# A change to a kernel

A Trainium2 kernel in raw Bass. Each change is traced through the code before it is run; then its result is given, and at the end why.

## The inputs

From the reference program:

~~~python
kernel_name = 'mk_decoder_preln_d1_seqx_r8_3b52e6'
~~~

The reference program's inputs, by name, type and shape:

~~~text
x: float32 [16, 64, 256]
ctx_512: float32 [16, 64, 64]
L0_attn_wq_codes: float32 [256, 2048]
L0_attn_wq_scales: float32 [8, 2048]
L0_attn_bq: float32 [2048]
L0_attn_wk_codes: float32 [256, 2048]
L0_attn_wk_scales: float32 [8, 2048]
L0_attn_bk: float32 [2048]
L0_attn_wv_codes: float32 [256, 2048]
L0_attn_wv_scales: float32 [8, 2048]
L0_attn_bv: float32 [2048]
L0_attn_wo_codes: float32 [2048, 256]
L0_attn_wo_scales: float32 [64, 256]
L0_attn_bo: float32 [256]
L0_xattn_Wq: float32 [2048, 256]
L0_xattn_w_kc_q: float32 [16, 128, 192]
L0_xattn_w_kc_kv: float32 [16, 128, 64]
L0_xattn_W_qr: float32 [16, 192, 64]
L0_xattn_W_kr: float32 [16, 64, 64]
L0_xattn_Wo: float32 [256, 2048]
L0_ffn_Wg: float32 [16, 256]
L0_ffn_W1: float32 [16, 176, 256]
L0_ffn_W3: float32 [16, 176, 256]
L0_ffn_W2: float32 [16, 256, 176]
L0_ffn_Ws1: float32 [352, 256]
L0_ffn_Ws3: float32 [352, 256]
L0_ffn_Ws2: float32 [256, 352]
~~~

## The kernel

This version passes the check below. Parts that the changes do not touch are left out, as marked.

~~~python
from contextlib import ExitStack
import concourse.bass as bass
from concourse import mybir
F = mybir.dt.float32
R = mybir.dt.float32r
ALU = mybir.AluOpType
ACT = mybir.ActivationFunctionType
AX = mybir.AxisListType.X
NT = 8
NH = 16
NU = 18
INV_SQRT_D = 128.0 ** -0.5
NE = 16
NB = 47
NF = NE
# ... lines 16 to 27 left out
BY_TANH = 8
DIRECT = 4
RINGED = (6, 2)
BLOCKS_OF = [min(NF + 4 * t + 3, NB - DIRECT) for t in range(NT)]
# ... lines 32 to 38 stand in the diff
        if s + 2 < NB:
# ... lines 40 to 70 stand in the diff
        ("values", 0, 2), ("outs", 0, 0), ("parts", 0, 2), ("weights_qk", 2, None), ("v", 1, 2),
        ("values", 0, 3), ("norm", 0, (4, 5)), ("v_out", 1, 2), ("parts", 0, 3), ("v", 1, 3), ("v_out", 1, 3),
        ("scales", 2, 1), ("scales", 2, 2), ("outs", 0, 1), ("scores", 1), ("weights_v", 2),
        ("center", 0, (4, 5)), ("context_turn",), ("outs", 0, 2), ("probs", 1), ("qk", 2, 0), ("exp", 1),
        ("qk", 2, 1), ("qk", 2, 2), ("qk", 2, 3), ("turn", 1, 0), ("v", 2, 0), ("turn", 1, 1), ("values", 1, 0),
# ... lines 76 to 116 left out
def middle():
    yield from [
# ... lines 119 to 185 left out
        ("low", 13, 1), ("block_back", 10), ("block_hidden", 12), ("block_turn", 14), ("low", 14, 0),
        ("low", 14, 1), ("block_back", 11), ("block_down", 9), ("low", 15, 0), ("expert", 15), ("fetch", 19),
        ("block_back", 12), ("block_turn", 15), ("block_hidden", 13), ("block_down", 10), ("low", 15, 1),
        ("block_hidden", 14), ("block_down", 11), ("fetch", 20), ("block_down", 12), ("block_back", 13),
        ("block_turn", 16), ("fetch", 21), ("block_hidden", 15), ("block_down", 13), ("block_turn", 17),
# ... lines 191 to 205 stand in the diff
        yield from step
    yield ("finish",)
ORDER = list(stage_order())
# ... lines 209 to 221 left out
    def wait_ge(self, sem, n):
        if n > self.seen.get(sem.name, 0):
            self.eng.wait_ge(sem, n)
            self.seen[sem.name] = n
class Banks:
    def __init__(self, ap, sem):
        self.ap = [ap[:, 512 * b:512 * b + 512] for b in range(8)]
        self.full = [sem(f"bank{b}_full") for b in range(8)]
        self.drained = [sem(f"bank{b}_drained") for b in range(8)]
        self.turn, self.fills, self.slot = [0] * 8, [0] * 8, {}
        self.lent, self.second = {}, {}
    def place(self, b, *name, steps=1):
        self.turn[b] += 1
        self.fills[b] += steps
        self.slot[name] = b, self.turn[b], self.fills[b]
        return self.ap[b], self.turn[b] - 1
# ... lines 238 to 242 left out
    def two(self, *name):
        return self.slot[name][0], self.second[name]
    def of(self, *name):
        return self.ap[self.slot[name][0]]
# ... lines 247 to 249 left out
    def filled(self, *name):
        b, _, n = self.slot[name]
        return self.full[b], n
    def emptied(self, *name):
        b, n, _ = self.slot[name]
        return self.drained[b], n
    def drain(self, *name):
        return self.drained[self.slot[name][0]]
def b3(t2, c):
    return t2.rearrange("p (a c) -> p a c", c=c)
# ... lines 260 to 264 left out
def program(nc, x, codes, scl, woc, wos, bq, bk, bv, bo, tabs, cks, plan, empty, kvc, wqr, wkr, kckv, wot,
            wqx, kcq, wg, w13, w2, ex, out):
    with ExitStack() as ctx:
        def sem(name):
            return ctx.enter_context(nc.semaphore(name))
        def at(name, offset, shape, dt=F):
            return nc.alloc_sbuf_tensor_at(name, shape, dt, offset=offset)
        ofs = [(nc.sbuf_base + 31) // 32 * 32]
# ... lines 273 to 280 left out
        xs = keep("xs", [128, NT, 256])
        yv_at = ofs[0]
        xTh = keep("xTh", [128, 2, 1024], R)
        xTl = keep("xTl", [128, 2, 1024], R)
# ... lines 285 to 298 stand in the diff
        half = keep("half", [128, 1])
        eps = keep("eps", [128, 1])
        rst = keep("rst", [128, 4])
# ... lines 302 to 311 left out
        xh = keep("xh", [128, 4, 256])
        cst = keep("cst", [128, 221])
        bias_rows = [cksb[0:2, :, :].rearrange("p a s -> p (a s)"), cst[0:2, 0:128]]
        MF = ofs[0]
        raw = [at(f"raw{i}", MF + 12288 * i, [128, 3, 2, 512]) for i in range(2)]
# ... lines 317 to 319 left out
        W = at("W", R1, [128, 2, 3, 2048], R)
        Ah = at("Ah", R1, [128, 2, 2, 1536], R)
        Al = at("Al", R1 + 24576, [128, 2, 2, 1536], R)
        R2 = R1 + 49152
        R3 = R2 + 36864
# ... lines 325 to 342 left out
        def corner(k):
            def take(name, shape, dt=F):
                size = 4
                for d in shape[1:]:
                    size *= d
                size = (size + 31) // 32 * 32
                assert spare[2 * k] + size <= spare[2 * k + 1]
                spare[2 * k] += size
                return at(name, spare[2 * k] - size, shape, dt)
# ... lines 352 to 363 left out
        yv = [at(f"yv{i}", yv_at + 4096 * i, [128, 4, 256]) for i in range(4)]
        wo = at("wo", R2, [128, NH, 256], R)
        S2 = R2 + 16384
        sclB = at("sclB", S2, [128, 3, 2, 512])
        wor = at("wor", S2 + 12288, [128, 4, 256])
        wob = at("wob", S2 + 16384, [128, 4, 256])
# ... lines 370 to 391 left out
        PT = [at(f"PT{i}", R3 + 32768 + 2048 * i, [128, 512]) for i in range(2)]
        OTh = [at(f"OTh{i}", R3 + 36864 + 2048 * i, [128, 512], R) for i in range(2)]
        OTl = [at(f"OTl{i}", R3 + 40960 + 2048 * i, [128, 512], R) for i in range(2)]
        qP = [at("qP0", R3, [128, 8, 512]), at("qP1", R2 + 16896, [128, 8, 512])]
        tt = [at(f"tt{i}", R3 + 16384 + 2048 * i, [128, 512]) for i in range(4)]
# ... lines 397 to 405 stand in the diff
            size = 4 * shape[1]
            ring[0] += n * size
            assert ring[0] <= sm_end
# ... lines 409 to 422 left out
        rows_of = nc.dram_tensor("rows_of_experts", (SPARE + 128, ROW), F).ap()
        parts_of = nc.dram_tensor("parts_of_tokens", (4 * 1024, 256), F).ap()
        tri128 = cst[:, 0:128]
        late, thr, list_at, weight_at = cst[:, 128:128 + NL], cst[:, 160:168], cst[:, 168:169], cst[:, 169:170]
        dst_id = cst[:, 173:205].bitcast(i32)
        count16 = cst[:, 205:221]
# ... lines 429 to 440 stand in the diff
        d_ex = [sem(f"expert{i}_in") for i in range(NE)]
        d_scat = [sem(f"tile{t}_out") for t in range(NT)]
# ... lines 443 to 451 stand in the diff
        s_mx, s_exp, s_sum, s_rs = sem("row_max"), sem("exp"), sem("row_sum"), sem("row_inverse")
        s_pb, s_match = sem("probs"), sem("matches")
        s_ot_hi, s_outs, s_x2, s_xb = sem("ot_hi"), sem("outs"), sem("x2"), sem("x_bias")
        s_kvt, s_kv2 = sem("kv_turned"), sem("kv2")
# ... lines 456 to 464 left out
        s_bsl, s_bx_hi, s_bt_hi, s_one = (sem(n) for n in ("bsilu", "bx_hi", "bt_hi", "one"))
        s_sum4 = sem("sum4")
        s_sl, s_sl2, s_gt_hi, s_y = sem("silu"), sem("silu2"), sem("gt_hi"), sem("y")
# ... lines 468 to 478 stand in the diff
            return [b3(t[:, 512 * n:512 * n + 512], 64) for n in range(2)]
        def by_side(t):
            sides = t[:, :].rearrange("p (h a k) -> p a h k", a=2, h=8)
# ... lines 482 to 490 left out
        def tensor_program():
# ... lines 492 to 500 left out
            def take(*name, steps=1):
                b = ring.pop(0)
                ring.append(b)
                free(b)
                return b, ps.place(b, *name, steps=steps)[0]
            def warm(n):
# ... lines 507 to 516 stand in the diff
                g, hq = divmod(c, 4)
                for i in range(4):
                    te.wait_ge(*ps.emptied("xT", 0, 4 * g + i))
                te.wait_ge(*wqk(hq, h))
                for m in range(2):
                    b, ap = take("qk", c, h, m)
                    n = 0
                    for kt in range(2):
                        for xp in (xTh, xTl):
                            mm = pe.matmul(ap, W[:, kt, m, 512 * hq + 128 * h:512 * hq + 128 * h + 128],
                                           xp[:, kt, 512 * g:512 * g + 512], start=(n == 0), stop=(n == 3))
                            n += 1
                    mm.then_inc(ps.full[b], 1)
            def v(c, i):
# ... lines 531 to 536 stand in the diff
                    for xp in (xTh, xTl):
                        mm = pe.matmul(ap, xp[:, kt, 128 * t:128 * t + 128], W[:, kt, 2, 512 * hq:512 * hq + 512],
                                       start=(n == 0), stop=(n == 3))
                        n += 1
                mm.then_inc(ps.full[b], 1)
            def scores(c):
                for h in range(4):
                    for m in range(2):
                        te.wait_ge(*ps.emptied("qk", c, h, m))
# ... lines 546 to 567 left out
            def values(c, i):
# ... lines 569 to 574 left out
                else:
                    two = ring[0:2]
# ... lines 577 to 611 left out
            def bias():
# ... lines 613 to 674 left out
            def quarters(g, q, first):
                k, (n0, n1) = 12 * g + 3 * q, (("lat", g, 2 * q + n) for n in range(2))
                tiles = [rp[(k + i) % 6] for i in range(3)]
                parts = (((n0, 0, 0, 0), (n0, 0, 1, 1), (n1, 1, 2, 1), (n1, 1, 3, 2)) if first else
# ... lines 679 to 830 left out
            def piece(b, o, size):
                return EW[:, weights[b] + o:weights[b] + o + size] if b < NF else EW[:, bass.ds(weights[b] + o, size)]
            def block_hidden(b):
# ... lines 834 to 850 left out
            def block_back(b):
# ... lines 852 to 856 left out
                pe.transpose(ap[:, 128:256], bgg[b % 2][:, 128:256], ident[:, :]).then_inc(ps.full[4 + b % 2], 1)
            def block_down(b):
# ... lines 859 to 866 left out
                pe.matmul(ap[:, 0:256], hi[:, 128:256], piece(b, 2176, 256), start=False,
                          stop=True).then_inc(ps.full[6 + b % 2], 1)
            def direct(k):
                b = NB - DIRECT + k
                ap, free = ps.place(1, "direct", k)
                if k == 0:
                    te.wait_ge(ps.drained[1], free)
# ... lines 874 to 888 stand in the diff
                    "query_weights": query_weights, "rotate": rotate, "latents": latents,
                    "latents_end": latents_end,
# ... lines 891 to 893 left out
                    "block_turn": block_turn, "block_hidden": block_hidden, "block_back": block_back,
                    "block_down": block_down}
            for name, *where in ORDER:
                if name in part:
                    part[name](*where)
# ... lines 899 to 908 stand in the diff
                    sc_.wait_ge(*ps.filled("v", 3 + 4 * (t // 4), 3))
                if s == 2:
                    sc_.wait_ge(*ps.emptied("lat", t // 4, 7))
                act(xTh[:, :, 128 * t:128 * t + 128], b3(ps.of("xT", s, t)[:, 0:256], 128),
                    ACT.Copy).then_inc(s_xT_hi, 1)
            def qk(c, h):
                i = 4 * (c % 4) + h
                sc_.wait_ge(d_cst, 48)
                if c > 0:
                    sc_.wait_ge(*ps.filled("s", c - 1, 1))
                sc_.wait_ge(*ps.filled("qk", c, h, 0))
                act(qT[:, h, :], ps.of("qk", c, h, 0), ACT.Identity,
                    bias=bqs[:, i:i + 1]).then_inc(ps.drain("qk", c, h, 0), 1)
                if h < 3:
                    sc_.wait_ge(*ps.filled("qk", c, h, 1))
                    act(kT[:, h, :], ps.of("qk", c, h, 1), ACT.Identity,
                        bias=bks[:, i:i + 1]).then_inc(ps.drain("qk", c, h, 1), 1)
            def v_out(c, i):
                if i % 2 == 0:
# ... lines 928 to 930 left out
                    act(V[:, i, :], ps.of("v", c, i), ACT.Copy).then_inc(ps.drain("v", c, i), 1)
            def exp(c):
                for n in range(2):
                    sc_.wait_ge(*ps.emptied("s", c, n))
                    part_ = by_bank(sm)[n]
                    act(part_, part_, ACT.Exp, scale=INV_SQRT_D).then_inc(s_exp, 1)
            def turn(c, i):
                sc_.wait_ge(*ps.filled("turn", c, i))
                sc_.wait_ge(s_ptz, 2)
# ... lines 940 to 946 left out
                act(dst[64:128, :, 1:4:2, :], src[64:128], ACT.Copy).then_inc(ps.drain("turn", c, i), 1)
            def parts(c, i):
                sc_.wait_ge(*ps.filled("pv", c, i))
                sc_.wait_ge(s_outs, 4 * c + i - 1)
                for of, src in values_of(c, i):
# ... lines 952 to 957 stand in the diff
                        ACT.Copy).then_inc(ps.drain("kv", q), 1)
            def query_key_blocks():
                sc_.wait_ge(s_wv_pool, 3)
                for pair in range(2):
                    for odd in range(2):
                        sc_.wait_ge(*ps.filled("mb", 2 * pair + odd))
                        act(Mb[:, 2 * pair:2 * pair + 2, odd, :, :].rearrange("p q k c -> p q (k c)"),
                            b3(ps.of("mb", 2 * pair + odd), 256), ACT.Copy).then_inc(ps.drain("mb", 2 * pair + odd), 1)
            def out_blocks():
                for q in range(4):
                    sc_.wait_ge(*ps.filled("fb", q))
                    act(Fb[:, 2 * q:2 * q + 2, :], b3(ps.of("fb", q), 256), ACT.Copy).then_inc(ps.drain("fb", q), 1)
            def query_weights(m):
                for h in (2 * m, 2 * m + 1):
                    sc_.wait_ge(*ps.filled("aw", h))
                    sc_.wait_ge(*ps.filled("v", 7, 3))
                    act(Ah[:, :, :, 96 * h:96 * h + 96],
                        ps.of("aw", h)[:, 0:384].rearrange("p (k a d) -> p k a d", k=2, a=2),
                        ACT.Copy).then_inc(s_aw_hi, 1)
# ... lines 977 to 984 left out
            def cross_exp(t):
                for n in range(2):
                    sc_.wait_ge(*ps.emptied("cs", t, n))
                    part_ = by_side(sm_of(t))[n]
# ... lines 989 to 1005 left out
            def route(n, part):
                if part == 0:
                    some = GROUPS[n][1]
                    sc_.wait_ge(*ps.emptied("lg", n))
                    part_ = work[n > 0].ex_l[:, 0:some, :]
# ... lines 1011 to 1037 left out
            def hidden(t):
                for u in range(2):
# ... lines 1040 to 1042 left out
                    act(sl[t % 2][:, u, :], ps.of("h", t, u)[:, 0:176], ACT.Tanh if t < BY_TANH else ACT.Silu,
                        scale=0.5 if t < BY_TANH else 1.0).then_inc(s_sl, 1)
            def turn_hidden(t):
# ... lines 1046 to 1048 left out
                act(gTh[t % 2][:, :], ps.of("gt", t)[:, 0:384], ACT.Copy).then_inc(s_gt_hi, 1)
            def block_turn(b):
# ... lines 1051 to 1053 left out
                act(xgh[b % 2][:, :], ps.of("bx", b)[:, 0:256], ACT.Copy).then_inc(s_bx_hi, 1)
            def block_hidden(b):
# ... lines 1056 to 1059 left out
            def block_back(b):
# ... lines 1061 to 1063 left out
                act(bth[b % 2][:, :], ps.of("bt", b)[:, 0:256], ACT.Copy).then_inc(s_bt_hi, 1)
            def block_down(b):
                sc_.wait_ge(*ps.filled("by", b))
                if b >= 4:
# ... lines 1068 to 1074 stand in the diff
                    "split2": split2, "copies": copies, "expert_in": expert_in, "expert": expert, "hidden": hidden,
                    "turn_hidden": turn_hidden, "block_turn": block_turn, "block_hidden": block_hidden,
                    "block_back": block_back, "block_down": block_down}
            for name, *where in ORDER:
                if name in part:
                    part[name](*where)
        def vector_program():
            ve = Engine(nc.vector)
            tt_, ts_, red = nc.vector.tensor_tensor, nc.vector.tensor_scalar, nc.vector.tensor_reduce
            copy, stt = nc.vector.tensor_copy, nc.vector.scalar_tensor_tensor
            def norm(s, tiles):
# ... lines 1086 to 1092 stand in the diff
                        ve.wait_ge(*ps.emptied("co", t))
                    nc.vector.bn_stats(bst[:, t % 4, 0:6], xs[:, t, :]).then_inc(s_bn, 1)
# ... lines 1095 to 1100 stand in the diff
                    tt_(bst[:, t % 4, 7:8], bst[:, t % 4, 7:8], eps[:, :], ALU.add).then_inc(s_var, 1)
            def center(s, tiles):
# ... lines 1103 to 1108 stand in the diff
                    elif s > 0:
                        ve.wait_ge(*ps.filled("xT", s - 1, t + 4))
                    if s == 2 and t >= 4:
# ... lines 1112 to 1127 stand in the diff
                else:
                    ve.wait_ge(d_head_scl, 16)
                    part_ = sclB[:, 0:2, :, 256:512]
                nc.vector.stream_shuffle(part_, part_, [0] * 32).then_inc(s_scl, 1)
            def weights_qk(hq, h):
                if hq != 1:
                    return
# ... lines 1135 to 1148 stand in the diff
                    ve.wait_ge(d_cst, 48)
                    if c > 0:
                        ve.wait_ge(*ps.filled("s", c - 1, 1))
                    ve.wait_ge(*ps.filled("qk", c, h, 1))
                    ts_(kT[:, h, :], ps.of("qk", c, h, 1), bks[:, i:i + 1], None,
                        ALU.add).then_inc(ps.drain("qk", c, h, 1), 1)
            def v_out(c, i):
                if i % 2 == 1:
# ... lines 1157 to 1159 left out
                    copy(V[:, i, :], ps.of("v", c, i)).then_inc(ps.drain("v", c, i), 1)
            def less_max(k, to, *name):
                for n in range(2):
# ... lines 1163 to 1167 left out
                    tt_(m3, s3, m.unsqueeze(2).to_broadcast([128, 8, 64]),
                        ALU.subtract).then_inc(ps.drain(*name, n), 1)
            def scores(c):
# ... lines 1171 to 1189 left out
            def parts(c, i):
# ... lines 1191 to 1194 left out
            def bias():
# ... lines 1196 to 1282 left out
            def route(n, part):
                t0, some = GROUPS[n]
                r, a, k, w = 11 * n, slice(0, some), t0, work[n > 0]
                def wide(ap, size):
                    return ap.unsqueeze(2).to_broadcast([128, some, size])
# ... lines 1288 to 1401 left out
            def mix(t):
                for u in range(2):
                    b = ps.of("h", t, u)
                    part_ = sl[t % 2][:, u, :]
# ... lines 1406 to 1414 left out
            def turn_low(t):
                ve.wait_ge(s_gt_hi, t + 1)
                tt_(gTl[t % 2][:, :], ps.of("gt", t)[:, 0:384], f32(gTh[t % 2][:, :]),
                    ALU.subtract).then_inc(ps.drain("gt", t), 1)
            def add_shared(t):
                ve.wait_ge(*ps.filled("y", t))
                tt_(xs[:, t, :], ps.of("y", t)[:, 0:256], xs[:, t, :], ALU.add).then_inc(ps.drain("y", t), 1)
            def block_turn(b):
                ve.wait_ge(s_bx_hi, b + 1)
                tt_(xgl[b % 2][:, :], ps.of("bx", b)[:, 0:256], f32(xgh[b % 2][:, :]),
                    ALU.subtract).then_inc(ps.drain("bx", b), 1)
            def block_hidden(b):
# ... lines 1427 to 1429 left out
                tt_(bgg[b % 2][:, 0:176], bsl[b % 2][:, :], ps.of("bh", b)[:, 176:352],
                    ALU.mult).then_inc(ps.drain("bh", b), 1)
            def block_back(b):
                ve.wait_ge(s_bt_hi, b + 1)
                src, hi = ps.of("bt", b), bth[b % 2]
# ... lines 1435 to 1441 stand in the diff
                    tt_(y4[:, 0:2, :], y4[:, 0:2, :], y4[:, 2:4, :], ALU.add).then_inc(s_sum4, 1)
                elif piece == 1:
                    ve.wait_ge(s_sum4, n + 1)
                    tt_(xs[:, t, :], y4[:, 0, :], xs[:, t, :], ALU.add).then_inc(s_sum4, 1)
                else:
                    ve.wait_ge(s_sum4, n + 2)
                    tt_(xs[:, t, :], y4[:, 1, :], xs[:, t, :], ALU.add).then_inc(s_y, 1)
            def match(k):
# ... lines 1450 to 1452 left out
                if k >= 2:
                    ve.wait_ge(*ps.filled("direct", k - 2))
                ts_(row_token[:, k:k + 1], xg[b % NX][:, 256:257].bitcast(i32), 2, None,
                    ALU.arith_shift_right).then_inc(s_match, 1)
                ve.wait_ge(s_match, 3 * k + 1)
                copy(row_tokenf[:, k:k + 1], row_token[:, k:k + 1]).then_inc(s_match, 1)
                ve.wait_ge(s_match, 3 * k + 2)
# ... lines 1460 to 1467 stand in the diff
                    "cross_norm": cross_norm, "cross_out": cross_out, "pad": pad, "ready": ready, "route": route,
                    "dispatch": dispatch, "table": table, "low": low, "mix": mix, "turn_low": turn_low,
                    "add_shared": add_shared, "block_turn": block_turn,
                    "block_hidden": block_hidden, "block_back": block_back, "total": total}
            for name, *where in ORDER:
                if name in part:
                    part[name](*where)
# ... lines 1475 to 1496 stand in the diff
                    op = tt_(kvu[:, :, a:a + 32], kvr[:, :, b:b + 32],
                             cksb[:, 1, a:a + 32].unsqueeze(1).to_broadcast([128, 16, 32]), ALU.mult)
                op.then_inc(s_kvt, 1)
                po.wait_ge(s_kvt, 1)
                po.wait_ge(s_kvz, 1)
                for q in range(2):
# ... lines 1503 to 1510 stand in the diff
                if hq == 0 and h >= 2:
                    po.wait_ge(d_head, 16)
                po.wait_ge(d_raw[hq % 2][0], 16 * (hq // 2 + 1))
                po.wait_ge(s_scl, 1 if hq == 0 and h < 2 else wide(hq, 0))
                lo, hi = (0, 512) if h is None else (128 * h, 128 * h + 128)
                tt_(W[:, :, 0:2, 512 * hq + lo:512 * hq + hi],
                    raw[hq % 2][:, 0:2, :, lo:hi].rearrange("p m k c -> p k m c"),
                    sclB[:, 0:2, :, lo:hi].rearrange("p m k c -> p k m c"), ALU.mult).then_inc(s_wqk_pool, 1)
            def weights_v(hq):
                if hq < 1:
                    return
                po.wait_ge(d_raw[hq % 2][1], 16 * (hq // 2 + 1))
                po.wait_ge(s_scl, wide(hq, 1))
                tt_(W[:, :, 2:3, 512 * hq:512 * hq + 512], raw[hq % 2][:, 2:3, :, :].rearrange("p m k c -> p k m c"),
                    sclB[:, 2:3, :, :].rearrange("p m k c -> p k m c"),
                    ALU.mult).then_inc(s_wv_pool, 1)
            def weights_wo(hq):
                po.wait_ge(d_wor, 16 * (hq + 1))
                po.wait_ge(s_scl, wide(hq, 2))
                tt_(wo[:, 4 * hq:4 * hq + 4, :], wor[:, :, :], wob[:, :, :], ALU.mult).then_inc(s_wo_pool, 1)
# ... lines 1531 to 1557 left out
            def low(i, part=None):
# ... lines 1559 to 1561 left out
                po.wait_ge(s_ex_hi, i + 1)
                tt_(EW[:, o + 1216:o + 2432], exr[i][:, :], f32(EW[:, o:o + 1216]), ALU.subtract).then_inc(s_ex_pool, 1)
            def scatter(t, of=(0, 1, 2, 3)):
                n = [k for k, (t0, some) in enumerate(GROUPS) if t0 <= t < t0 + some][0]
                po.wait_ge(d_clear, 160)
                po.wait_ge(s_pos, n + 1)
                po.wait_ge(s_meta, 2 * sum(GROUPS[n]))
                po.wait_ge(s_copies, t + 1)
# ... lines 1570 to 1573 left out
            def block_down(b):
                if b >= NB - DIRECT:
                    return
                po.wait_ge(*ps.emptied("by", b))
# ... lines 1578 to 1584 stand in the diff
                if name in part:
                    part[name](*where)
        def sync_program():
            sp = Engine(nc.sync)
            dma = nc.sync.dma_start
            def scales_in(hq, k):
                to, of = ((sclB[0:128:32, 0:2, :, :], scl[hq][:, 0:2, :, :]), (sclB[0:128:32, 2:3, :, :], scl[hq][:, 2:3, :, :]),
# ... lines 1592 to 1621 stand in the diff
                if hq == 2:
                    dma(tab[:, :, :, :], tabs).then_inc(d_tab, 16)
                    dma(rowb[:, :], bo.partition_broadcast(128)).then_inc(d_tab, 16)
            def query_key_blocks():
                sp.wait_ge(*wo_(3))
                sp.wait_ge(*wv(3))
                dma(Mq[:, :, :], wqr).then_inc(d_mw, 16)
                dma(Mk[:, :, :], wkr).then_inc(d_mw, 16)
                sp.wait_ge(s_xb, 1)
                dma(cst[:, :], plan[:, 0:221]).then_inc(d_plan, 16)
            def out_blocks():
                sp.wait_ge(*ps.filled("mb", 3))
                dma(Fk[:, :, :], kckv).then_inc(d_fw, 16)
                dma(Fo[:, :, :], wot).then_inc(d_fw, 16)
                sp.wait_ge(*ps.filled("fb", 3))
                dma(wgr[:, :, :], wg).then_inc(d_fw, 16)
# ... lines 1638 to 1649 left out
            def clear(k):
                if k < 8:
                    part_ = rows_of[2048 * k:2048 * k + 2048, :].rearrange("(p j) c -> p (j c)", p=128)
# ... lines 1653 to 1671 left out
            def fetch(b):
                if b == 0:
                    for t in range(NT):
                        sp.wait_ge(d_scat[t], 64)
                    sp.wait_ge(*ps.filled("xT", 2, 7))
                if b == NX:
                    dma(token7[:, :], plan[:, 221:349]).then_inc(d_plan, 16)
                if b >= NX:
                    sp.wait_ge(d_yb[b % NX], 16 * (b // NX))
                if b < NF:
                    row = CAP * b
                    dma(xg[b % NX][:, :], rows_of[row:row + 128, :]).then_inc(d_xg[b % NX], 16)
                    return
                sp.wait_ge(*ps.emptied("table"))
# ... lines 1686 to 1688 left out
                dma(xg[b % NX][:, :], rows_of[bass.ds(row, 128), :]).then_inc(d_xg[b % NX], 16)
            def results(t):
                last = BLOCKS_OF[t] - 1
                for i in range(max(0, last + 1 - NX), last + 1):
                    sp.wait_ge(d_yb[i % NX], 16 * (i // NX + 1))
                if t < 4:
# ... lines 1695 to 1706 stand in the diff
            def finish():
                sp.wait_ge(d_out, 16 * STORES)
            load_first()
            part = {"load_w": load_w, "query_key_blocks": query_key_blocks, "out_blocks": out_blocks,
# ... lines 1711 to 1826 left out
~~~

## The check

Each version is built for the chip and then run in the instruction-level simulator with its race detector on. The run must end, and the outputs must be finite and agree with the reference within bounds. A version can fail by a data race, a semaphore race, a deadlock, NaN or inf, wrong values, a read of memory that it has not written, or a refusal by the build. The simulator fills memory that was never written with NaN and refuses most reads of bytes that still belong to an earlier tile.

## Change 1, to the kernel above

~~~diff
--- before.py
+++ after.py
@@ -32,7 +32,7 @@
 STORES = 5
 MIDDLE_TO = 16
 def block_order():
-    for s in range(MIDDLE_TO, NB - 1):
+    for s in range(MIDDLE_TO, NB + 2):
         step = []
         if s + AHEAD < NB:
             step += [("fetch", s + AHEAD)]
@@ -40,31 +40,33 @@
             step += [("block_turn", s + 2)]
         if s < NB:
             step += [("block_hidden", s)]
+        if s >= NB - DIRECT + 3:
+            step += [("direct", s - (NB - DIRECT + 3))]
         if 1 <= s <= NB:
             step += [("block_back", s - 1)]
         if s >= 2:
             step += [("block_down", s - 2)]
-        for t in range(NT - 2):
-            if s == BLOCKS_OF[t] + 3:
+        if s == NB + 1:
+            step += [("direct", DIRECT - 1)]
+        for t in range(NT - 1):
+            if s == min(BLOCKS_OF[t] + 3, NB + 1):
                 step += [("results", t)]
             for k in range(3):
                 if t < 6 and s == BLOCKS_OF[t] + 5 + k:
                     step += [("total", t, k)]
                     if k == 2 and t % 2 == 1:
                         step += [("store", t - 1, 2)]
-        for k in range(2):
+        if s == NB - 1:
+            step += [("results", 7)]
+        for k in range(DIRECT):
             if s == NB - DIRECT + k + 1:
                 step += [("match", k)]
         yield step
-    yield [("results", 6), ("results", 7), ("store", 4, 2)]
-    yield [("block_hidden", NB - 1), ("block_back", NB - 2), ("block_down", NB - 3), ("block_back", NB - 1)]
-    yield [("direct", 0), ("match", 2), ("block_down", NB - 2), ("direct", 1), ("match", 3), ("block_down", NB - 1)]
-    yield [("direct", 2), ("direct", 3), ("total", 5, 2)]
-    yield [("planes", 0), ("planes", 1)] + [("total", 6, k) for k in range(3)] + [("add_direct",)]
+    yield [("add_direct",)] + [("total", 6, k) for k in range(3)] + [("total", 7, k) for k in range(3)]
     yield [("store", 6, 1), ("store", 7, 1)]
 def rounds():
     yield from [
-        ("scales", 1, 1), ("weights_v", 1), ("scores", 0), ("load_w", 2), ("qk", 1, 0), ("qk", 1, 1),
+        ("scales", 1, 1), ("weights_v", 1), ("context",), ("scores", 0), ("load_w", 2), ("qk", 1, 0), ("qk", 1, 1),
         ("probs", 0), ("weights_wo", 1), ("exp", 0), ("qk", 1, 2), ("qk", 1, 3), ("turn", 0, 0), ("turn", 0, 1),
         ("v_out", 1, 0), ("scales", 1, 2), ("v", 1, 0), ("values", 0, 0), ("parts", 0, 0), ("turn", 0, 2),
         ("values", 0, 1), ("v", 1, 1), ("parts", 0, 1), ("v_out", 1, 1), ("turn", 0, 3), ("scales", 2, 0),
@@ -191,15 +193,15 @@
         ("block_back", 14),
     ]
 def stage_order():
-    yield from [("norm", 0, (0, 1, 2, 3)), ("scales", 0, 0, 0), ("center", 0, (0, 1, 2, 3)), ("warm", 30)]
-    yield from [("norm_turn", 0, t) for t in range(4)]
-    yield from [("scales", 0, 0, 1)] + [("weights_qk", 0, h) for h in range(4)]
-    yield from [("warm", 8), ("scales", 0, 1), ("weights_v", 0)]
-    yield from [("scales", 0, 2), ("context",), ("weights_wo", 0), ("load_w", 1)]
+    yield from [("warm", 12), ("spread",), ("norm", 0, (0, 1)), ("norm", 0, (2, 3)), ("clean",), ("center", 0, (0,)),
+                ("center", 0, (1,)), ("center", 0, (3,)), ("warm", 6), ("weights_v", 0), ("norm_turn", 0, 0),
+                ("warm", 4), ("norm_turn", 0, 1), ("center", 0, (2,)), ("warm", 4), ("v", 0, 0), ("scales", 0, 0, 0),
+                ("norm_turn", 0, 2), ("norm_turn", 0, 3), ("weights_qk", 0, 0), ("weights_qk", 0, 1), ("v", 0, 1),
+                ("v_out", 0, 0), ("v_out", 0, 1), ("scales", 0, 0, 1), ("v", 0, 2), ("v", 0, 3), ("v_out", 0, 2),
+                ("v_out", 0, 3), ("weights_qk", 0, 2), ("weights_qk", 0, 3), ("scales", 0, 2), ("load_w", 1),
+                ("scales", 1, 0), ("weights_wo", 0)]
     yield from [("qk", 0, h) for h in range(4)]
-    yield from [("scales", 1, 0), ("weights_qk", 1, None)]
-    for i in range(4):
-        yield from [("v", 0, i), ("v_out", 0, i)]
+    yield ("weights_qk", 1, None)
     yield from rounds()
     yield from middle()
     for step in block_order():
@@ -285,14 +287,17 @@
         ident = keep("ident", [128, 128])
         kv_at = ofs[0]
         kv1 = keep("kv1", [128, 16, 128])
+        sclB1 = at("sclB1", kv_at, [128, 2, 2, 512])
         kv2 = keep("kv2", [128, 16, 128])
         tab = keep("tab", [128, 3, 4, 64])
+        sclV = at("sclV", ofs[0], [4, 2, 512])
         sm = keep("sm", [128, 1024])
         sm_end = ofs[0]
         bqs = keep("bqs", [128, NH])
         bks = keep("bks", [128, NH])
         bvs = keep("bvs", [128, NH])
         cksb = keep("cksb", [128, 2, 64])
+        quarter = at("quarter", ofs[0], [4, 128])
         rowb = keep("rowb", [128, 256])
         bv2 = keep("bv2", [128, NH, 2], R)
         bst = keep("bst", [128, 4, 8])
@@ -397,9 +402,9 @@
         rp = [at(f"rp{i}", (R3 + 24576 if i < 3 else R2 - 12288) + 4096 * i, [128, 2, 512]) for i in range(6)]
         PX = at("PX", R3 + 36864, [128, 2, 8, 64])
         CT = at("CT", R3 + 40960, [128, 8, 128])
-        kvr = at("kvr", R3 + 32768, [128, 16, 64])
-        kvt = at("kvt", R3 + 36864, [128, 16, 64])
-        kvu = at("kvu", R3 + 40960, [128, 16, 64])
+        kvr = at("kvr", R2 + 8192, [128, 16, 64])
+        kvt = at("kvt", R2 + 12288, [128, 16, 64])
+        kvu = at("kvu", R3 + 28672, [128, 16, 64])
         assert R3 + 45056 <= nc.sbuf_usable_end
         ring = [kv_at]
         def turn_by_turn(name, n, shape, dt=F):
@@ -429,12 +434,13 @@
         psum = nc.alloc_psum_tensor("psum", [128, 4096], F)
         ps = Banks(psum, sem)
         s_ident, s_half, s_kvz, s_ptz = (sem(n) for n in ("ident", "half", "kv_zero", "pt_zero"))
-        d_x, d_cst, d_kvr = [sem("x0_in"), sem("x1_in")], sem("bias_in"), sem("kv_in")
+        d_x, d_cst, d_kvr = [sem("x01_in"), sem("x23_in"), sem("x47_in")], sem("bias_in"), sem("kv_in")
         d_tab, d_head, d_head_scl = sem("tables_in"), sem("codes0_heads23_in"), sem("scales0_heads23_in")
         s_clean, s_clean_pool = sem("scales_zero"), sem("scales_zero_by_pool")
         d_raw = [[sem(f"codes{i}_qk_in"), sem(f"codes{i}_v_in")] for i in range(2)]
         d_scl = [sem("scales_qk_in"), sem("scales_v_in"), sem("scales_wo_in")]
         s_scl = sem("scales_wide")
+        d_scl1, s_xh_act = sem("scales1_qk_in"), sem("xhat_by_act")
         d_wor = sem("wo_in")
         d_mw, d_fw, d_aw = sem("m_in"), sem("f_in"), [sem("aw0_in"), sem("aw1_in")]
         d_shared, d_plan, d_clear = sem("shared_in"), sem("plan_in"), sem("cleared")
@@ -443,9 +449,8 @@
         d_xg = [sem(f"block{i}_in") for i in range(NX)]
         d_yb = [sem(f"parts{i}_out") for i in range(NX)]
         d_yv = [sem(f"parts_in{i}") for i in range(4)]
-        d_yv7 = [d_yv[3], sem("parts_in7_late")]
         d_out = sem("stored")
-        s_wqk_dve, s_wv_dve = sem("wqk_by_dve"), sem("wv_by_dve")
+        s_wqk_dve = sem("wqk_by_dve")
         s_wqk_pool, s_wv_pool, s_wo_pool = sem("wqk_by_pool"), sem("wv_by_pool"), sem("wo_by_pool")
         s_bn, s_mv, s_var, s_rstd, s_xh, s_xT_hi = (sem(n) for n in ("bn", "mean_var", "var_eps", "rstd", "xhat",
                                                                      "xT_hi"))
@@ -468,11 +473,11 @@
         def wqk(hq, h):
             return (s_wqk_pool, 1 + h) if hq == 0 else (s_wqk_dve, 1) if hq == 1 else (s_wqk_pool, hq + 3)
         def wv(hq):
-            return (s_wv_dve, 1) if hq == 0 else (s_wv_pool, hq)
+            return ps.emptied("scales_v", 1) if hq == 0 else (s_wv_pool, hq)
         def wo_(hq):
             return s_wo_pool, hq + 1
         def wide(hq, k):
-            return 3 * hq + k + 2
+            return 3 * hq + k + 1 if hq > 0 else 3 if k == 2 else 2
         def sm_of(t):
             return sm2 if t in (4, 6) else sm
         def by_bank(t):
@@ -507,10 +512,19 @@
                 te.wait_ge(s_ident, 2)
                 for _ in range(n):
                     pe.transpose(ps.ap[7][:, 0:128], ident[:, :], ident[:, :])
+            def spread():
+                te.wait_ge(s_clean, 3)
+                te.wait_ge(d_scl[1], 16)
+                for kt in range(2):
+                    b, ap = take("scales_v", kt)
+                    pe.matmul(ap, quarter[:, :], sclV[:, kt, :], start=True, stop=True).then_inc(ps.full[b], 1)
             def norm_turn(s, t):
                 b, ap = take("xT", s, t)
                 te.wait_ge(s_ident, 2)
-                te.wait_ge(s_xh, 8 * s + t + 1)
+                if s == 0 and t in (1, 3):
+                    te.wait_ge(s_xh_act, t + 1)
+                else:
+                    te.wait_ge(s_xh, 8 * s + t + 1)
                 pe.transpose(ap[:, 0:128], xh[:, t % 4, 0:128], ident[:, :])
                 pe.transpose(ap[:, 128:256], xh[:, t % 4, 128:256], ident[:, :]).then_inc(ps.full[b], 1)
             def qk(c, h):
@@ -531,6 +545,7 @@
                 g, hq = divmod(c, 4)
                 t = 4 * g + i
                 te.wait_ge(*wv(hq))
+                te.wait_ge(*ps.emptied("xT", 0, t))
                 b, ap = take("v", c, i)
                 n = 0
                 for kt in range(2):
@@ -874,15 +889,8 @@
                 te.wait_ge(s_match, 3 * k + 3)
                 te.wait_ge(*ps.emptied("by", b))
                 pe.matmul(ap[:, 0:256], match_[k % 2][:, :], yb[b % 4][:, :], start=(k == 0),
-                          stop=False).then_inc(ps.full[1], 1)
-            def planes(piece):
-                te.wait_ge(d_yv7[piece], 16 * (2 - piece))
-                for k in (2 * piece, 2 * piece + 1):
-                    mm = pe.matmul(ps.ap[1][:, 0:256], ident[:, :], yv[3][:, k, :], start=False, stop=(k == 3))
-                if piece == 1:
-                    ps.place(1, "planes")
-                    mm.then_inc(ps.full[1], 1)
-            part = {"direct": direct, "planes": planes, "warm": warm, "norm_turn": norm_turn, "qk": qk, "v": v, "scores": scores, "turn": turn,
+                          stop=(k == DIRECT - 1)).then_inc(ps.full[1], 1)
+            part = {"direct": direct, "warm": warm, "spread": spread, "norm_turn": norm_turn, "qk": qk, "v": v, "scores": scores, "turn": turn,
                     "values": values, "outs": outs, "context_turn": context_turn, "bias": bias,
                     "bias_row": bias_row,
                     "query_key_blocks": query_key_blocks, "out_blocks": out_blocks,
@@ -899,10 +907,19 @@
         def scalar_program():
             sc_ = Engine(nc.scalar)
             act = nc.scalar.activation
+            nc.scalar.dma_start(sclV[:, :, :], scl[0][:, 2, :, :]).then_inc(d_scl[1], 16)
             sc_.wait_ge(s_clean, 1)
             nc.scalar.dma_start(sclB[0:128:32, 0:2, :, 0:256], scl[0][:, 0:2, :, 0:256]).then_inc(d_scl[0], 16)
             for dst, src in ((bqs[:, :], bq), (bks[:, :], bk), (bvs[:, :], bv)):
                 nc.scalar.dma_start(dst, src).then_inc(d_cst, 16)
+            def center(s, tiles):
+                for t in tiles:
+                    if s > 0 or t not in (1, 3):
+                        continue
+                    sc_.wait_ge(s_rstd, t + 1)
+                    act(xh[:, t, :], xs[:, t, :], ACT.Identity, bias=bst[:, t, 0:1]).then_inc(s_xh_act, 1)
+                    sc_.wait_ge(s_xh_act, t)
+                    act(xh[:, t, :], xh[:, t, :], ACT.Copy, scale=rst[:, t:t + 1]).then_inc(s_xh_act, 1)
             def norm_turn(s, t):
                 sc_.wait_ge(*ps.filled("xT", s, t))
                 if s == 1:
@@ -952,6 +969,7 @@
                     op = act(by_batch(OTh[i % 2][:, :])[of], src, ACT.Copy)
                 op.then_inc(s_ot_hi, 1)
             def context_turn():
+                sc_.wait_ge(s_wqk_dve, 1)
                 for q in range(4):
                     sc_.wait_ge(*ps.filled("kv", q))
                     act(kv1[:, 4 * q:4 * q + 4, :], b3(ps.of("kv", q), 128),
@@ -1068,7 +1086,7 @@
                     sc_.wait_ge(d_yb[(b - 4) % NX], 16 * ((b - 4) // NX + 1))
                 act(yb[b % 4][:, :], ps.of("by", b)[:, 0:256], ACT.Copy,
                     scale=xg[b % NX][:, 257:258]).then_inc(ps.drain("by", b), 1)
-            part = {"norm_turn": norm_turn, "qk": qk, "v_out": v_out, "exp": exp, "turn": turn, "parts": parts,
+            part = {"center": center, "norm_turn": norm_turn, "qk": qk, "v_out": v_out, "exp": exp, "turn": turn, "parts": parts,
                     "context_turn": context_turn, "query_key_blocks": query_key_blocks, "out_blocks": out_blocks,
                     "query_weights": query_weights, "latents_end": latents_end, "cross_exp": cross_exp,
                     "cross_turn": cross_turn, "cross_values": cross_values, "route": route, "split13": split13,
@@ -1086,7 +1104,7 @@
                 k = 8 * s + 1
                 for t in tiles:
                     if s == 0:
-                        ve.wait_ge(d_x[t // 4], 16)
+                        ve.wait_ge(d_x[min(t // 2, 2)], 16)
                     elif s == 1:
                         ve.wait_ge(s_x2, t + 1)
                     else:
@@ -1095,6 +1113,13 @@
                 for t in tiles:
                     ve.wait_ge(s_bn, k + t)
                     nc.vector.bn_aggr(bst[:, t % 4, 6:8], bst[:, t % 4, 0:6]).then_inc(s_mv, 1)
+                if s == 0 and tiles[0] < 4:
+                    t, two = tiles[0], slice(tiles[0], tiles[0] + 2)
+                    ve.wait_ge(s_mv, k + t + 1)
+                    ts_(bst[:, t + 1, 0:1], bst[:, t + 1, 6:7], -1.0, None, ALU.mult)
+                    ve.wait_ge(s_half, 2)
+                    tt_(bst[:, two, 7], bst[:, two, 7], eps[:, :].to_broadcast([128, 2]), ALU.add).then_inc(s_var, 2)
+                    return
                 for t in tiles:
                     ve.wait_ge(s_mv, k + t)
                     ve.wait_ge(s_half, 2)
@@ -1103,6 +1128,8 @@
                 k = 8 * s + 1
                 for t in tiles:
                     i = t % 4
+                    if s == 0 and t in (1, 3):
+                        continue
                     ve.wait_ge(s_rstd, k + t)
                     if t >= 4:
                         ve.wait_ge(*ps.filled("xT", s, t - 4))
@@ -1112,16 +1139,22 @@
                         ve.wait_ge(s_copies, t - 3)
                     stt(out=xh[:, i, :], in0=xs[:, t, :], scalar=bst[:, i, 6:7],
                         in1=rst[:, i:i + 1].to_broadcast([128, 256]), op0=ALU.subtract,
-                        op1=ALU.mult).then_inc(s_xh, 1)
+                        op1=ALU.mult).then_inc(s_xh, 2 if s == 0 and t in (0, 2) else 1)
             def norm_turn(s, t):
                 ve.wait_ge(s_xT_hi, 8 * s + t + 1)
                 tt_(xTl[:, :, 128 * t:128 * t + 128], b3(ps.of("xT", s, t)[:, 0:256], 128),
                     f32(xTh[:, :, 128 * t:128 * t + 128]), ALU.subtract).then_inc(ps.drain("xT", s, t), 1)
             nc.vector.memset(sclB[:, 0:2, :, 0:256], 0.0).then_inc(s_clean, 1)
+            nc.vector.memset(sclB1[:, 0:1, :, :], 0.0).then_inc(s_clean, 1)
+            ve.wait_ge(s_ident, 2)
+            copy(b3(quarter[:, :], 32), ident[0:4, 0:4].unsqueeze(2).to_broadcast([4, 4, 32])).then_inc(s_clean, 1)
             def scales(hq, k, piece=None):
                 part_ = (sclB[:, 0:2, :, :], sclB[:, 2:3, :, :], wob[:, :, :])[k]
-                if piece is None:
-                    ve.wait_ge(d_scl[k], 16 * (hq + 1))
+                if (hq, k) == (1, 0):
+                    ve.wait_ge(d_scl1, 16)
+                    part_ = sclB1[:, :, :, :]
+                elif piece is None:
+                    ve.wait_ge(d_scl[k], 16 * (hq + (k > 0)))
                 elif piece == 0:
                     ve.wait_ge(d_scl[0], 16)
                     part_ = sclB[:, 0:2, :, 0:256]
@@ -1135,14 +1168,15 @@
                 ve.wait_ge(d_raw[hq][0], 16)
                 ve.wait_ge(s_scl, wide(hq, 0))
                 tt_(W[:, :, 0:2, 512:1024], raw[1][:, 0:2, :, :].rearrange("p m k c -> p k m c"),
-                    sclB[:, 0:2, :, :].rearrange("p m k c -> p k m c"), ALU.mult).then_inc(s_wqk_dve, 1)
+                    sclB1[:, :, :, :].rearrange("p m k c -> p k m c"), ALU.mult).then_inc(s_wqk_dve, 1)
             def weights_v(hq):
                 if hq > 0:
                     return
                 ve.wait_ge(d_raw[0][1], 16)
-                ve.wait_ge(s_scl, wide(0, 1))
-                tt_(W[:, :, 2:3, 0:512], raw[0][:, 2:3, :, :].rearrange("p m k c -> p k m c"),
-                    sclB[:, 2:3, :, :].rearrange("p m k c -> p k m c"), ALU.mult).then_inc(s_wv_dve, 1)
+                for kt in range(2):
+                    ve.wait_ge(*ps.filled("scales_v", kt))
+                    tt_(W[:, kt, 2, 0:512], raw[0][:, 2, kt, :], ps.of("scales_v", kt),
+                        ALU.mult).then_inc(ps.drain("scales_v", kt), 1)
             def qk(c, h):
                 if h == 3:
                     i = 4 * (c % 4) + h
@@ -1435,7 +1469,7 @@
                 tt_(btl[b % 2][:, :], src[:, 0:128], f32(hi[:, 0:128]), ALU.subtract)
                 tt_(hi[64:128, 128:256], src[0:64, 128:256], f32(hi[0:64, 128:256]), ALU.subtract).then_inc(ps.drain("bt", b), 1)
             def total(t, piece):
-                y4, n = yv[t % 4], 2 * t
+                y4, n = yv[t % 4], 2 * t + (t >= 6)
                 if piece == 0:
                     ve.wait_ge(*ps.emptied("y", t))
                     ve.wait_ge(d_yv[t % 4], 16 * (t // 4 + 1))
@@ -1460,8 +1494,8 @@
                 ts_(match_[k % 2][:, :], token7[:, :], row_tokenf[:, k:k + 1], None, ALU.is_equal).then_inc(s_match, 1)
             def add_direct():
                 ve.wait_ge(*ps.emptied("y", 7))
-                ve.wait_ge(*ps.filled("planes"))
-                tt_(xs[:, 7, :], ps.ap[1][:, 0:256], xs[:, 7, :], ALU.add).then_inc(s_y, 1)
+                ve.wait_ge(*ps.filled("direct", DIRECT - 1))
+                tt_(xs[:, 7, :], ps.ap[1][:, 0:256], xs[:, 7, :], ALU.add).then_inc(s_sum4, 1)
             part = {"match": match, "add_direct": add_direct, "norm": norm, "center": center, "norm_turn": norm_turn, "scales": scales, "weights_qk": weights_qk,
                     "weights_v": weights_v, "qk": qk, "v_out": v_out, "scores": scores, "probs": probs, "parts": parts, "bias": bias, "bias_row": bias_row, "rows": rows,
                     "query_weights": query_weights, "rotate": rotate, "gate": gate, "cross_scores": cross_scores,
@@ -1475,22 +1509,31 @@
         def gpsimd_program():
             po = Engine(nc.gpsimd)
             tt_ = nc.gpsimd.tensor_tensor
-            nc.gpsimd.memset(sclB[:, 0:2, :, 256:512], 0.0).then_inc(s_clean_pool, 1)
             nc.gpsimd.memset(ident[:, :], 0.0).then_inc(s_ident, 1)
             po.wait_ge(s_ident, 1)
             nc.gpsimd.affine_select(out=ident[:, :], in_=ident[:, :], compare_op=ALU.not_equal, fill=1.0, base=0,
                                     pattern=[[-1, 128]], channel_multiplier=1).then_inc(s_ident, 1)
-            nc.gpsimd.memset(sclB[:, 2:3, :, :], 0.0).then_inc(s_clean_pool, 1)
-            nc.gpsimd.memset(wob[:, :, :], 0.0).then_inc(s_clean_pool, 1)
+            nc.gpsimd.memset(sclB[:, 0:2, :, 256:512], 0.0).then_inc(s_clean_pool, 1)
             nc.gpsimd.memset(half[:, :], -0.5).then_inc(s_half, 1)
             nc.gpsimd.memset(eps[:, :], 1e-5).then_inc(s_half, 1)
-            nc.gpsimd.memset(kv2[:, :, :], 0.0).then_inc(s_kvz, 1)
+            nc.gpsimd.memset(wob[:, :, :], 0.0).then_inc(s_clean_pool, 1)
+            nc.gpsimd.memset(sclB1[:, 1:2, :, :], 0.0).then_inc(s_clean_pool, 1)
+            def clean():
+                nc.gpsimd.memset(sclB[:, 2:3, :, :], 0.0).then_inc(s_clean_pool, 1)
+                for i in range(2):
+                    nc.gpsimd.memset(PT[i][:, :], 0.0).then_inc(s_ptz, 1)
             def norm(s, tiles):
                 po.wait_ge(s_half, 1)
+                if s == 0 and tiles[0] < 4:
+                    two = slice(tiles[0], tiles[0] + 2)
+                    po.wait_ge(s_var, tiles[0] + 2)
+                    tt_(rst[:, two], bst[:, two, 7], half[:, :].to_broadcast([128, 2]), ALU.pow).then_inc(s_rstd, 2)
+                    return
                 for t in tiles:
                     po.wait_ge(s_var, 8 * s + t + 1)
                     tt_(rst[:, t % 4:t % 4 + 1], bst[:, t % 4, 7:8], half[:, :], ALU.pow).then_inc(s_rstd, 1)
             def context():
+                nc.gpsimd.memset(kv2[:, :, :], 0.0).then_inc(s_kvz, 1)
                 po.wait_ge(d_kvr, 32)
                 tt_(kvt[:, :, :], kvr[:, :, :], cksb[:, 0, :].unsqueeze(1).to_broadcast([128, 16, 64]), ALU.mult)
                 for a, b in ((0, 32), (32, 0)):
@@ -1503,8 +1546,6 @@
                     lo, hi = 64 * q, 64 * q + 64
                     tt_(kv2[lo:hi, :, lo:hi], kvt[lo:hi, :, :], kvu[lo:hi, :, :], ALU.add).then_inc(s_kv2, 1)
                     po.wait_ge(s_kv2, q + 1)
-                for i in range(2):
-                    nc.gpsimd.memset(PT[i][:, :], 0.0).then_inc(s_ptz, 1)
             def weights_qk(hq, h):
                 if hq == 1:
                     return
@@ -1578,7 +1619,7 @@
                 to = bass.IndirectOffsetOnAxis(ap=xg[b % NX][:, 256:257].bitcast(i32), axis=0)
                 nc.gpsimd.indirect_dma_start(out=parts_of, out_offset=to, in_=yb[b % 4][:, :],
                                              in_offset=None, bounds_check=4 * 1024 - 1, oob_is_err=False).then_inc(d_yb[b % NX], 16)
-            part = {"norm": norm, "context": context, "weights_qk": weights_qk, "weights_v": weights_v,
+            part = {"clean": clean, "norm": norm, "context": context, "weights_qk": weights_qk, "weights_v": weights_v,
                     "weights_wo": weights_wo, "bias_row": bias_row, "rotate": rotate, "split13": split13, "split2": split2,
                     "low": low, "scatter": scatter, "block_down": block_down}
             for name, *where in ORDER:
@@ -1592,30 +1633,36 @@
                           (wob[0:128:32, :, :], wos[hq]))[k]
                 dma(to, of).then_inc(d_scl[k], 16)
             def load_first():
-                dma(xs[:, 0:4, :], x[:, 0:4, :]).then_inc(d_x[0], 16)
-                dma(raw[0][:, 0:2, :, 0:256], codes[0][:, 0:2, :, 0:256]).then_inc(d_raw[0][0], 16)
+                for n in range(2):
+                    dma(xs[:, 2 * n:2 * n + 2, :], x[:, 2 * n:2 * n + 2, :]).then_inc(d_x[n], 16)
+                dma(raw[0][:, 2:3, :, :], codes[0][:, 2:3, :, :]).then_inc(d_raw[0][1], 16)
                 sp.wait_ge(s_clean_pool, 1)
                 dma(sclB[0:128:32, 0:2, :, 256:512], scl[0][:, 0:2, :, 256:512]).then_inc(d_head_scl, 16)
+                dma(raw[0][:, 0:2, :, 0:256], codes[0][:, 0:2, :, 0:256]).then_inc(d_raw[0][0], 16)
                 dma(raw[0][:, 0:2, :, 256:512], codes[0][:, 0:2, :, 256:512]).then_inc(d_head, 16)
                 sp.wait_ge(s_clean_pool, 3)
-                scales_in(0, 1)
-                dma(raw[0][:, 2:3, :, :], codes[0][:, 2:3, :, :]).then_inc(d_raw[0][1], 16)
+                sp.wait_ge(s_clean, 2)
                 scales_in(0, 2)
-                dma(wor[:, :, :], woc[0]).then_inc(d_wor, 16)
+                dma(sclB1[0:128:32, :, :, :], scl[1][:, 0:2, :, :]).then_inc(d_scl1, 16)
             def load_w(hq):
                 if hq >= 2:
                     sp.wait_ge(*wv(hq - 2))
                 dma(raw[hq % 2][:, 0:2, :, :], codes[hq][:, 0:2, :, :]).then_inc(d_raw[hq % 2][0], 16)
                 if hq == 1:
+                    dma(wor[:, :, :], woc[0]).then_inc(d_wor, 16)
+                dma(raw[hq % 2][:, 2:3, :, :], codes[hq][:, 2:3, :, :]).then_inc(d_raw[hq % 2][1], 16)
+                if hq == 1:
+                    sp.wait_ge(s_clean_pool, 4)
+                    sp.wait_ge(*wv(0))
+                    scales_in(1, 1)
                     dma(kvr[:, :, :], kvc).then_inc(d_kvr, 16)
                     dma(cksb[:, :, :], cks).then_inc(d_kvr, 16)
-                dma(raw[hq % 2][:, 2:3, :, :], codes[hq][:, 2:3, :, :]).then_inc(d_raw[hq % 2][1], 16)
-                if hq == 1:
-                    dma(xs[:, 4:8, :], x[:, 4:8, :]).then_inc(d_x[1], 16)
-                sp.wait_ge(*wqk(hq - 1, 3))
-                scales_in(hq, 0)
-                sp.wait_ge(*wv(hq - 1))
-                scales_in(hq, 1)
+                    dma(xs[:, 4:8, :], x[:, 4:8, :]).then_inc(d_x[2], 16)
+                else:
+                    sp.wait_ge(*wqk(hq - 1, 3))
+                    scales_in(hq, 0)
+                    sp.wait_ge(*wv(hq - 1))
+                    scales_in(hq, 1)
                 sp.wait_ge(*wo_(hq - 1))
                 scales_in(hq, 2)
                 dma(wor[:, :, :], woc[hq]).then_inc(d_wor, 16)
@@ -1695,12 +1742,8 @@
                     sp.wait_ge(*ps.filled("y", 7))
                 else:
                     sp.wait_ge(s_y, t - 3)
-                planes = parts_of[512 * t:512 * t + 512, :].rearrange("(p k) c -> p k c", k=4)
-                if t < 7:
-                    dma(yv[t % 4][:, :, :], planes).then_inc(d_yv[t % 4], 16)
-                    return
-                for n in range(2):
-                    dma(yv[3][:, 2 * n:2 * n + 2, :], planes[:, 2 * n:2 * n + 2, :]).then_inc(d_yv7[n], 16)
+                dma(yv[t % 4][:, :, :], parts_of[512 * t:512 * t + 512, :].rearrange("(p k) c -> p k c", k=4)
+                    ).then_inc(d_yv[t % 4], 16)
             def store(t, n):
                 sp.wait_ge(s_y, t + n)
                 dma(out[:, t:t + n, :], xs[:, t:t + n, :]).then_inc(d_out, 16)
~~~

### Trace

1. Hunks in order.
 - `block_order`: `s` now runs to `NB + 1`; "direct", "results", "match" and "total" are re-placed, and "planes" is gone.
 - `rounds`/`stage_order`: ("context",) moves into the rounds; "spread", "clean" and single-tile "center" appear; v(0,*) comes before qk(0,*).
 - Buffers: `sclB1` over kv1, `sclV` over sm, `quarter` over rowb; kvr, kvt and kvu move.
 - Semaphores: three `d_x`, plus `d_scl1` and `s_xh_act`; `d_yv7` and `s_wv_dve` dropped.
 - `wv` and `wide` renumbered.
 - PE: spread, norm_turn, v, direct. ACT: sclV DMA, center, context_turn wait.
 - DVE: norm pair, center, memsets and quarter, scales, weights, total, add_direct.
 - Pool: memset order, clean, norm pair, context. SP: load_first, load_w, results.

2. Block tail. NB=47, DIRECT=4, so s ends at 48.
 - s=46 gives hidden 46, direct 0, back 45, down 44. s=47 gives direct 1, back 46, down 45. s=48 gives direct 2, down 46, direct 3. Every block is covered once.
 - match(k) falls at s=44+k. Can match 2 and direct 0 wait on each other at s=46? match 2 waits `filled("direct", 0)`. direct 0 needs match 0 (s=44) and `emptied("by", 43)` (ACT, s=45). No cycle.
 - match 3 (s=47) waits for direct 1, which needs match 1 and by 44 (s=46). direct 3 needs by 46, filled just before it.
 - `stop=(k == DIRECT - 1)` ends the group in bank 1, and `add_direct` waits `filled("direct", DIRECT - 1)`. Closed.

3. Totals. `n = 2 * t + (t >= 6)`.
 - Totals 0..5 leave s_sum4 at 12, and add_direct makes it 13. total 6 has n=13: piece 0 makes 14 and piece 1 waits 14, then piece 1 makes 15 and piece 2 waits 15. total 7 has n=15: 16, then 17. Exact.
 - add_direct and total 7 both update xs[:,7]. Piece 1 of total 7 waits 16, which implies add_direct is complete.
 - s_y reaches 7 and 8 for store(6,1) and store(7,1). There are still five stores.
 - results(7) waits s_y >= 4, so yv[3] is free. `d_yv[3]` reaches 32, the value total 7 asks for.
 - BLOCKS_OF[5]=39 puts total 5 at s=44..46 and store(4,2) at 46. results 6 and 7 fall at s=46, after the scatter of block 42 at s=44.

4. Statistics.
 - Pair (0,1): k=1, so the wait `s_mv, k + t + 1` is 2; pair (2,3) gives 4. Both aggregates are complete, so writing column 0 of bst is safe.
 - `s_var` goes to 2 and 4, `s_rstd` to 2 and 4. Tile 4 then continues at 5. Counts match.
 - The negated mean carries no increment. Does ACT see it? The next DVE instruction increments s_var, Pool waits on it and increments s_rstd, and ACT waits on that. The VectorE queue is strict FIFO, as the PSUM page of the Trainium skill says.
 - bn_stats of tile 5 overwrites bst[:,1,0] much later. DVE norm_turn 1 has by then waited on s_xT_hi, downstream of ACT's read.

5. Centering.
 - s_xh_act for t=1: first act makes 1, the wait is 1, the second makes 2, and PE waits 2. For t=3: 3, 3, 4, 4.
 - DVE increments s_xh by 2 for tiles 0 and 2, giving 2 and 4; PE waits 1 and 3. Tile 4 expects 5 and gets it.
 - Identity with a pointer bias and Copy with a pointer scale compute (x-mean)*rstd. Copy with a pointer scale already stands in `block_down`.

6. spread.
 - quarter[k, 32a+c] = ident[k, a], so the product puts sclV[p//32] in row p. That is what the shuffle gave. Contraction is 4 and the output 512 fp32, one bank.
 - The writers are the ACT DMA (`d_scl[1]` 16) and the DVE copy after `s_ident` 2 (s_clean 3). PE waits on both.
 - `weights_v(0)` reads one PSUM and one SBUF operand, which is legal on VectorE.
 - Overlays: sclV is 4096 bytes, equal to sm. sm is first written after DVE consumed scales_v. quarter is 512 bytes inside rowb's 1024, and rowb is loaded in load_w(2) after `wv(0)`.

7. Banks. Does `warm` on bank 7 collide with a taken bank? The last warm follows four takes (two scales_v, xT 0, xT 1), the same number that preceded `warm(8)` before. The initial ring is left out. The two added takes also keep the parity of `ring[0:2]`.

8. Scale counters.
 - DVE order is (0,0,0), (0,0,1), (0,2), (1,0), (1,1), (1,2), (2,0): s_scl 1 to 7. `wide` gives 2, 3, 4, 5, 6, 7 for these, with 1 used for early heads. Match.
 - d_scl[0]: piece 0 gives 16 and hq=2 waits 32, correct since hq=1 uses d_scl1. d_scl[1]: 16 from ACT, then (1,1) waits 32; SP issues it only after `wv(0)`, so the two queues are ordered.
 - s_clean_pool counts upper sclB, wob, upper sclB1, then sclB row 2. SP waits 1, 3 and 4 before the matching DMAs, and `s_clean` 2 before sclB1.

9. load_w(1) loses `wqk(0, 3)`. Can load_w(2) overwrite raw[0] too early? SP still waits `wo_(0)`, and Pool issues weights_wo(0) after all four weights_qk(0,h); each Pool core works its queue in order. raw[0] row 2 is covered by `wv(0)`. scales_in(2,0) waits `wqk(1, 3)`, after both Pool readers and the DVE shuffles. Closed.

10. sclB1 is 8192 bytes, exactly kv1. ACT's context_turn now waits `s_wqk_dve, 1`, after the last read. kv2 begins beyond it.

11. Context.
 - kvr and kvt lie at R2+8192 and R2+12288, which are wo heads 8..15. weights_wo(0) and (1) write bytes 0..8191. weights_wo(2) is Pool's own later work, after the waits on `s_kv2`.
 - kvr's DMA waits for nothing on wo heads 8..15, which no one has written yet.
 - PT no longer shares with kvr, so clearing PT in "clean" is safe, and s_ptz still reaches 2.
 - kvu is at R3+28672..32767. The lines placing qT, kT, V and probs are left out; the printed neighbours there are rp (later) and PT (starting at R3+32768). No printed line shows a conflict, but this stays open.

12. Start-up cycle test.
 - DVE: norms, center 0, weights_v 0, turns 0 and 1, center 2, scales, turns 2 and 3. ACT: centers 1 and 3, turns 0..3, v_out 0. PE: spread, turns 0 and 1, v(0,0), turns 2 and 3.
 - v(0,0) needs DVE turn 0, issued before. Turn 2 needs center 2, behind DVE turn 1, which needs ACT turn 1, needing PE turn 1. All precede. The ninth take needs a bank freed by weights_v(0), if the ring has eight.
 - SP's wait for weights_wo(0) has wor[0], its scales and codes issued earlier. weights_v(1) on Pool needs scales(1,1), issued after `wv(0)`. No cycle.

13. Weighing. No count, lifetime or order fails in the printed lines. The added v wait on `emptied("xT", 0, t)` covers v running before qk. The riskiest printed access is SP rewriting raw[0] without `wqk(0, 3)`, closed by `sp.wait_ge(*wo_(hq - 1))`. The residual doubt is kvu's neighbours and the hidden ring. The forecast is a pass.

Verdict before the run: it passes the check (chance of passing: 77 in 100).

### Result

The version passed the check. It also gave the right result on a Trainium2 chip.

## Why change 1 passed

A near version failed with a semaphore race:

~~~text
SemaphoreRace: SP (I-9558) increments semaphore 135:scales_v_in from 16 to 32 and is not ordered after PE (I-242)'s wait for it >= 16, which can be met by Activation (I-5954) (incremented it to 16) and also by this update: on hardware the wait may pass after either.
~~~

From that version to this one:

~~~diff
--- before.py
+++ after.py
@@ -1654,4 +1654,5 @@
                 if hq == 1:
                     sp.wait_ge(s_clean_pool, 4)
+                    sp.wait_ge(*wv(0))
                     scales_in(1, 1)
                     dma(kvr[:, :, :], kvc).then_inc(d_kvr, 16)
~~~

The weak place is `d_scl[1]`, named scales_v_in, which two queues now raise. ACT issues the load of `sclV` with `then_inc(d_scl[1], 16)`; SP's `scales_in(1, 1)` takes the same semaphore to 32. In `spread`, PE waits `te.wait_ge(d_scl[1], 16)`. Nothing else orders SP's increment after that wait or after ACT's increment, so it could be met by either DMA.

This version keeps it right with `sp.wait_ge(*wv(0))` before `scales_in(1, 1)`. Here `wv(0)` is `ps.emptied("scales_v", 1)`: DVE drains that bank only after `filled("scales_v", 1)`, which PE raises in `spread` behind its own wait. PE's wait is therefore past before SP issues the load.

The near version lacks just that line. Its message names the consequence: SP "increments semaphore 135:scales_v_in from 16 to 32 and is not ordered after PE (I-242)'s wait for it >= 16". The remaining `sp.wait_ge(s_clean_pool, 4)` counts Pool memsets and says nothing of PE. The rule, that a wait must not be reachable by an unordered later increment, comes from the message. The Trainium skill's DMA page gives a related hazard: two DMAs in flight on one semaphore can fill each other's count.

The trace in hindsight. The forecast was right. Step 8 decided it: "SP issues it only after `wv(0)`, so the two queues are ordered", which is the order the near version lost. Its s_scl values 1 to 7 and the `d_scl` targets 16 and 32 recount correctly, as do step 3's 12 to 17 on s_sum4 and step 5's s_xh_act values.

Step 13 weighs "The riskiest printed access is SP rewriting raw[0]" and does not name the place the near version exposes: SP's increment of scales_v_in, guarded only by `sp.wait_ge(*wv(0))`.

Steps 7 and 11 rested on left-out lines, the initial ring and the neighbours of kvu; the pass leaves neither as a failure in the simulator. The chip run gave the right result.

To carry over. When a change lets a second queue issue the first DMA on a semaphore, check that the later DMA's increment is ordered, for every engine's wait for the earlier count, after that wait or after the increments it counted, here through the bank drain that follows PE's wait.
